# A change to a kernel

A Trainium2 kernel in raw Bass. Each change is traced through the code before it is run; then its result is given, and at the end why.

## The inputs

From the reference program:

~~~python
kernel_name = 'mk_adj_preln_d2_adj_r2_6bee4f'
~~~

The reference program's inputs, by name, type and shape:

~~~text
x: float32 [16, 512, 256]
adj: int32 [16, 512, 512]
L0_gnn_W1: float32 [256, 512]
L0_gnn_att_src1: float32 [4, 128]
L0_gnn_att_dst1: float32 [4, 128]
L0_gnn_b1: float32 [512]
L0_gnn_W2: float32 [512, 256]
L0_gnn_att_src2: float32 [1, 256]
L0_gnn_att_dst2: float32 [1, 256]
L0_gnn_b2: float32 [256]
L1_gnn_W: float32 [256, 256]
L1_gnn_a: float32 [512, 1]
~~~

## The kernel

This version passes the check below. Parts that the changes do not touch are left out, as marked.

~~~python
from contextlib import ExitStack
from typing import NamedTuple
import concourse.bass as bass
from concourse import mybir
P = 128
F32 = mybir.dt.float32
F32R = mybir.dt.float32r
BF16 = mybir.dt.bfloat16
I32 = mybir.dt.int32
ALU = mybir.AluOpType
ACT = mybir.ActivationFunctionType
AX = mybir.AxisListType
BATCHES = 16
NODES = 512
DIM = 256
HEADS = 4
HEAD_DIM = 128
WIDE = HEADS * HEAD_DIM
W1_WIDTH = WIDE + 32 + HEADS
NC = NODES // P
KC = DIM // P
EPS = 1e-5
SETTLED = {"after": 1, "front": 9, "back": 8, "tail": 2}
SLOPE = 0.2
FALL = 1.0 - SLOPE
GRAPHS = {"after": -1, "front": 0, "back": 1, "tail": 2}
class Graph(NamedTuple):
    n: object
    half: object
    slot: int
class Step:
    def __init__(self, t, even=None):
        self.t = t if even is None else even * 2 + (2 + t)
        self.looped = even is not None
        self.parity = t % 2
        def graph(back):
            if even is None:
                n = t - back
                return Graph(n, n // 2, n % 2) if 0 <= n < BATCHES else None
            m = 2 + t - back
            return Graph(even * 2 + m, even + m // 2, m % 2)
        self.after, self.front, self.back, self.tail = graph(-1), graph(0), graph(1), graph(2)
    def has(self, graph):
        return {"after": self.after, "front": self.front, "back": self.back, "tail": self.tail}[graph] is not None
def count_before(s, of):
    if s.looped:
        return s.t * sum(of.values()) + (of["after"] - of["back"] - 2 * of["tail"])
    return sum(of[g] * min(max(s.t - late, 0), BATCHES) for g, late in GRAPHS.items())
group1 = (slice(0, WIDE // 2), slice(WIDE // 2, W1_WIDTH))
class Ring:
    def __init__(self, *order):
        self.order = order
        self.of = {g: sum(c for _, graph, c in order if graph == g) for g in GRAPHS}
        assert sum(self.of.values()) % 2 == 0
    def before(self, s):
        n = count_before(s, self.of)
        return n, (self.of["after"] + self.of["back"]) % 2 if s.looped else n % 2
    def use(self, s, name, i=0):
        at = i
        for what, graph, count in self.order:
            if what == name:
                break
            if s.has(graph):
                at += count
        base, odd = self.before(s)
        return base + at, (odd + at) % 2
    def last(self, s, back):
        base, odd = self.before(s)
        return base - back, (odd + back) % 2
def older(use):
    return not isinstance(use, int) or use >= 2
TURN = Ring(("elu3", "back", 1), ("mask", "front", 2), ("hn1", "after", KC), ("elu0", "front", 1),
            ("elu1", "front", 1), ("hn2", "back", KC), ("elu2", "front", 1))
PROJ = Ring(("proj1", "front", 2 * NC), ("proj2", "back", NC), ("proj3", "back", NC))
SUMS = Ring(("sum3", "tail", 2), ("head0", "front", 2), ("sum2", "back", NC), ("head1", "front", 2),
            ("head2", "front", 2), ("head3", "front", 2))
WHOLE = Ring(("elu3", "back", 1), ("hn1", "after", KC), ("elu0", "front", 1), ("elu1", "front", 1),
             ("hn2", "back", KC), ("elu2", "front", 1))
ROWS = Ring(("shift3", "tail", 1), ("q3", "tail", 1), ("rows1", "front", 1), ("shift1", "front", 1),
            ("q1_0", "front", 1), ("rows2", "back", 1), ("shift2", "back", 1), ("q2", "back", 1),
            ("q1_1", "front", 1), ("q1_2", "front", 1), ("q1_3", "front", 1), ("rows3", "back", 1))
def steps(engine, step):
    for t in range(-1, 2):
        step(Step(t))
    with engine.Fori(0, (BATCHES - 4) // 2) as i:
        for t in range(2):
            step(Step(t, i))
    for t in range(BATCHES - 2, BATCHES + 2):
        step(Step(t))
def gat_block(nc, x, adj, W1, src1, dst1, b1, W2, src2, dst2, b2, W3, a3, out):
    with ExitStack() as ctx:
        def sb(name, shape, dt=F32):
            return ctx.enter_context(nc.sbuf_tensor(name, shape, dt))
        def bank(name):
            return ctx.enter_context(nc.psum_tensor(name, [P, 512], F32))
        def sem(name):
            return ctx.enter_context(nc.semaphore(name))
# ... lines 98 to 102 left out
        w2 = [sb(f"w2_{i}", [P, HEADS, DIM + 2], F32R) for i in range(2)]
# ... lines 104 to 106 left out
        minus_one = sb("minus_one", [P, 1])
# ... lines 108 to 113 left out
        mask = [sb(f"mask{s}", [P, NC, NODES], BF16) for s in range(2)]
# ... lines 115 to 139 left out
            def turned(self, c):
                if self.heads == 1:
                    return self.cols[:, c, :]
                return xl1_flat[:, c * W1_WIDTH + WIDE:c * W1_WIDTH + WIDE + P]
# ... lines 144 to 147 left out
        sc1, sc2, sc3 = Scores("1", HEADS), Scores("2", 1), Scores("3", 1)
        y1 = sb("y1", [P, NC, HEADS, HEAD_DIM + 1])
        xl2 = sb("xl2", [P, NC, DIM + 2])
        xl3 = sb("xl3", [P, NC, DIM + 2])
# ... lines 152 to 158 left out
        h2T = [sb(f"h2T_{i}", [P, HEADS, NODES], F32R) for i in range(2)]
# ... lines 160 to 200 left out
        hi_made, lo_made = sem("hi_made"), sem("lo_made")
# ... lines 202 to 205 left out
        cols_made = [sem(f"cols_made{i}") for i in range(3)]
        diag_made = [sem(f"diag_made{i}") for i in range(3)]
# ... lines 208 to 224 left out
        def spread(row):
            return row.to_broadcast([P, row.shape[1]])
        block = ctx.enter_context(nc.Block())
        @block.sync
        def _(sp):
            sp.dma_start(x_in[0][:], x_v[0]).then_inc(x_loaded[0], 16)
            sp.dma_start(w1_whole[:, :, 0:WIDE], W1.rearrange("(c p) n -> p c n", p=P)).then_inc(w1_loaded, 16)
            sp.dma_start(att1[:, 0, :], spread(src1.rearrange("(o h) f -> o (h f)", o=1))).then_inc(w1_loaded, 16)
            sp.dma_start(att1[:, 1, :], spread(dst1.rearrange("(o h) f -> o (h f)", o=1))).then_inc(w1_loaded, 16)
            sp.dma_start(adj_in[:], adj_v[0]).then_inc(adj_loaded, 16)
            sp.dma_start(w2_whole[:, :, 0:DIM], W2.rearrange("(c p) n -> p c n", p=P)).then_inc(w_loaded, 16)
            sp.dma_start(att2[:, 0, :], spread(src2)).then_inc(w_loaded, 16)
            sp.dma_start(att2[:, 1, :], spread(dst2)).then_inc(w_loaded, 16)
            sp.dma_start(w3_whole[:, :, 0:DIM], W3.rearrange("(c p) n -> p c n", p=P)).then_inc(w_loaded, 16)
            a3_v = a3.rearrange("(t f) o -> t (f o)", t=2)
            sp.dma_start(att3[:, 0, :], spread(a3_v[0:1, :])).then_inc(w_loaded, 16)
            sp.dma_start(att3[:, 1, :], spread(a3_v[1:2, :])).then_inc(w_loaded, 16)
            sp.dma_start(bias1[:], spread(b1.rearrange("(o n) -> o n", o=1))).then_inc(w_loaded, 16)
            sp.dma_start(bias2[:], spread(b2.rearrange("(o n) -> o n", o=1))).then_inc(w_loaded, 16)
            sp.dma_start(x_in[1][:], x_v[1]).then_inc(x_loaded[1], 16)
            def step(s):
                if s.front and s.after:
                    sp.wait_ge(mask_made, s.front.n + 1)
                    sp.dma_start(adj_in[:], adj_v[s.after.n]).then_inc(adj_loaded, 16)
                if s.tail:
                    sp.wait_ge(out_made, s.tail.n + 1)
                    sp.dma_start(out_v[s.tail.n], o[:]).then_inc(out_stored, 16)
                if s.front and (s.looped or s.t < BATCHES - 2):
                    sp.wait_ge(xb_made, s.front.n + 1)
                    sp.wait_ge(hn_made[0], s.front.n + 1)
                    sp.dma_start(x_in[s.front.slot][:], x_v[s.front.n + 2]).then_inc(x_loaded[s.front.slot], 16)
            steps(sp, step)
            sp.wait_ge(out_stored, 16 * BATCHES)
        @block.gpsimd
        def _(pool):
# ... lines 260 to 267 left out
            for lift in (0, 32):
                nc.gpsimd.affine_select(out=pick_f, in_=pick_f, compare_op=ALU.not_equal, fill=1.0, base=-lift,
                                        pattern=[[-1, HEADS], [0, P]], channel_multiplier=1).then_inc(pool_settled, 1)
                pool.wait_ge(pool_settled, 3 + lift // 32)
            nc.gpsimd.tensor_copy(pick[:], pick_f).then_inc(pool_consts, 1)
# ... lines 273 to 285 left out
            def split_weights():
                pool.wait_ge(w_hi_made, 1)
                nc.gpsimd.tensor_tensor(w1[1][:, :, 0:WIDE], w1_whole[:, :, 0:WIDE],
                                        w1[0][:, :, 0:WIDE].bitcast(F32), ALU.subtract).then_inc(features_split, 1)
                pool.wait_ge(w_hi_made, 2)
                for w, w_whole in ((w2, w2_whole), (w3, w3_whole)):
                    nc.gpsimd.tensor_tensor(w[1][:, :, 0:DIM], w_whole[:, :, 0:DIM], w[0][:, :, 0:DIM].bitcast(F32),
                                            ALU.subtract).then_inc(features_split, 1)
            def lesser(s, name, i, parts, at):
                use, b = WHOLE.use(s, name, i)
                pool.wait_ge(hi_made, use + 1)
                nc.gpsimd.tensor_tensor(parts[1][:, at, :], whole[b][:], parts[0][:, at, :].bitcast(F32), ALU.subtract
                                        ).then_inc(lo_made, 1)
            def step(s):
                if not s.looped and s.t == 0:
                    split_weights()
                if s.back:
                    lesser(s, "elu3", 0, h2T, 3)
                if s.front:
                    pool.wait_ge(r_made[0], s.front.n + 1)
                    for h in range(HEADS):
                        nc.gpsimd.tensor_tensor(
                            y1[:, :, h, 0:HEAD_DIM], xl1[:, :, h * HEAD_DIM:(h + 1) * HEAD_DIM],
                            y1[:, :, h, HEAD_DIM:HEAD_DIM + 1].to_broadcast([P, NC, HEAD_DIM]), ALU.mult
                        ).then_inc(y1_made, 1)
                if s.after:
                    rstd(s.after, 0, norm1)
                if s.tail:
                    use, _ = SUMS.use(s, "sum3", 1)
                    pool.wait_ge(sums_free, use + 1)
                    if s.looped or s.tail.n > 0:
                        pool.wait_ge(out_stored, s.tail.n * 16)
                    nc.gpsimd.tensor_tensor(o[:], small[:], xb[s.tail.slot][:], ALU.add).then_inc(out_made, 1)
                if s.front:
                    if s.tail:
                        pool.wait_ge(out_made, s.tail.n + 1)
                    if not s.looped and s.t == 0:
                        pool.wait_ge(w_loaded, 16 * 8)
                    pool.wait_ge(x_loaded[s.front.slot], s.front.half * 16 + 16)
                    nc.gpsimd.tensor_tensor(xb[s.front.slot][:], x_in[s.front.slot][:],
                                            bias2[:, None, :].to_broadcast([P, NC, DIM]), ALU.add
                                            ).then_inc(xb_made, 1)
                if s.after:
                    for c in range(KC):
                        lesser(s, "hn1", c, norm1.T, c)
                if s.back:
                    rstd(s.back, 1, norm2)
                if s.front:
                    lesser(s, "elu0", 0, h2T, 0)
                    lesser(s, "elu1", 0, h2T, 1)
                if s.back:
                    for c in range(KC):
                        lesser(s, "hn2", c, norm2.T, c)
                if s.front:
                    lesser(s, "elu2", 0, h2T, 2)
            steps(pool, step)
        @block.scalar
        def _(act):
            def from_proj(s, name, i, dst):
                use, b = PROJ.use(s, name, i)
                act.wait_ge(proj_full, use + 1)
                nc.scalar.copy(dst, proj_b[b][:, 0:dst.shape[-1]]).then_inc(proj_free, 1)
            def turned_whole(s, name, i, function, bias):
                use, b = TURN.use(s, name, i)
                act.wait_ge(turn_full, use + 1)
                use, k = WHOLE.use(s, name, i)
                if older(use):
                    act.wait_ge(lo_made, use - 1)
                nc.scalar.activation(whole[k][:], turn_b[b][:], function, bias=bias).then_inc(turn_free, 1)
            def turned_hi(s, name, i, parts, at):
                use, _ = TURN.use(s, name, i)
                act.wait_ge(turn_free, use + 1)
                nc.scalar.copy(parts[0][:, at, :], whole[WHOLE.use(s, name, i)[1]][:]).then_inc(hi_made, 1)
            def relu_of_row(s, b, name, which, sc):
                use, k = ROWS.use(s, "rows" + name)
                act.wait_ge(diag_made[which], b.n + 1)
                at = slice(sc.split_at, sc.split_at + sc.heads)
                nc.scalar.activation(relu_row[at, :], rows_b[k][at, :], ACT.Relu, bias=sc.neg[at, :]).then_inc(rows_free, 1)
            def q_row(s, b, name, which, sc):
                use, _ = ROWS.use(s, "rows" + name)
                at = slice(sc.split_at, sc.split_at + sc.heads)
                act.wait_ge(rows_free, use + 1)
                nc.scalar.activation(sc.split[at, :], relu_row[at, :], ACT.Exp, scale=-FALL)
                nc.scalar.activation(row[at, :], relu_row[at, :], ACT.Exp, scale=-FALL).then_inc(row_made[which], 1)
            def row3(s):
                use, k = ROWS.use(s, "rows3")
                act.wait_ge(diag_made[2], s.back.n + 1)
                nc.scalar.activation(sc3.split[0:1, :], rows_b[k][0:1, :], ACT.Identity, bias=sc3.neg[0:1, :]
                                     )
                nc.scalar.activation(row[0:1, :], rows_b[k][0:1, :], ACT.Identity, bias=sc3.neg[0:1, :]
                                     ).then_inc(rows_free, 1)
            def normalise(b, which, norm, src):
                act.wait_ge(shift_made[which], b.n + 1)
                for c in range(NC):
                    last = nc.scalar.activation(norm.out[:, c, :], src[:, c, :], ACT.Identity,
                                                scale=norm.rstd[:, c:c + 1], bias=norm.shift[:, c:c + 1])
                last.then_inc(hn_made[which], 1)
            def r_cols(s, name, which, sc, low):
                use, _ = ROWS.use(s, "shift" + name)
                act.wait_ge(rows_free, use + 1)
                nc.scalar.activation(sc.r[:], sc.rel[:], ACT.Exp, scale=FALL)
                nc.scalar.activation(low, sc.rel[:], ACT.Exp, scale=SLOPE).then_inc(r_made[which], 1)
            def elu_exp(h, use):
                act.wait_ge(sums_free, use + 1)
                nc.scalar.activation(ez[h % 2][:], z1[h % 2][:], ACT.Exp, bias=minus_one[:]).then_inc(ez_made, 1)
            def elu_turned(s, h):
                turned_whole(s, f"elu{h}", 0, ACT.Identity, minus_one[:])
                turned_hi(s, f"elu{h}", 0, h2T, h)
            def low_sums(s, a):
                use, b = SUMS.use(s, "sum3", a)
                act.wait_ge(sums_full, use + 1)
                nc.scalar.activation(small[:, 2 * a:2 * a + 2, :], sums_b[b][:].rearrange("p (c f) -> p c f", c=2),
                                     ACT.Copy, scale=SLOPE).then_inc(small_made, 1)
            def mask_turned(s, j):
                use, b = TURN.use(s, "mask", j)
                act.wait_ge(turn_full, use + 1)
                for k in range(2):
                    c = 2 * j + k
# ... lines 404 to 407 left out
            def exps3(s, c):
                act.wait_ge(expo_made, s.tail.n * NC + (c + 1))
                nc.scalar.activation(prob3[:, c, :], prob3[:, c, :], ACT.Exp, scale=keep[:, c:c + 1]).then_inc(e3_made, 1)
            def scale3(s, c):
                act.wait_ge(rz3_made, s.tail.n * NC + (c + 1))
                nc.scalar.activation(xl3[:, c, 0:DIM], xl3[:, c, 0:DIM], ACT.Copy, scale=rz3[:, c:c + 1]).then_inc(y3_made, 1)
            def proj1(s, c, halves=range(2)):
                for g in halves:
                    from_proj(s, "proj1", 2 * c + g, xl1[:, c, group1[g]])
            def round_weights():
                act.wait_ge(w1_loaded, 16 * 3)
                nc.scalar.copy(w1[0][:, :, 0:WIDE], w1_whole[:, :, 0:WIDE]).then_inc(w_hi_made, 1)
                act.wait_ge(w_loaded, 16 * 8)
                nc.scalar.copy(w2[0][:, :, 0:DIM], w2_whole[:, :, 0:DIM])
                nc.scalar.copy(w3[0][:, :, 0:DIM], w3_whole[:, :, 0:DIM]).then_inc(w_hi_made, 1)
            def step(s):
                if not s.looped and s.t == 0:
                    round_weights()
                if s.front:
                    if s.looped or s.t != 0:
                        act.wait_ge(y1_made, s.front.n * HEADS)
                    proj1(s, 0)
                if s.back:
                    elu_exp(3, SUMS.last(s, 1)[0])
                if s.front:
                    proj1(s, 1, range(0, 1))
                if s.tail:
                    use, b = ROWS.use(s, "q3")
                    act.wait_ge(rows_full, use + 1)
                    nc.scalar.activation(low_row[:], rows_b[b][:], ACT.Copy, scale=SLOPE).then_inc(low_row_made, 1)
                if s.front:
                    proj1(s, 1, range(1, 2))
                if s.tail:
                    exps3(s, 0)
                if s.front:
                    proj1(s, 2)
                if s.back:
                    turned_whole(s, "elu3", 0, ACT.Identity, minus_one[:])
                if s.tail:
                    exps3(s, 1)
                if s.front:
                    proj1(s, 3)
                if s.back:
                    turned_hi(s, "elu3", 0, h2T, 3)
                if s.tail:
                    exps3(s, 2)
                if s.front:
                    relu_of_row(s, s.front, "1", 0, sc1)
                if s.tail:
                    exps3(s, 3)
                if s.back:
                    from_proj(s, "proj2", 0, xl2[:, 0, :])
                if s.front:
                    q_row(s, s.front, "1", 0, sc1)
# ... lines 462 to 488 left out
                if s.back:
                    act.wait_ge(r_made[1], s.back.n + 1)
                    for c in range(NC):
                        nc.scalar.activation(xl2[:, c, 0:DIM], xl2[:, c, 0:DIM], ACT.Copy,
                                             scale=xl2[:, c, DIM:DIM + 1]).then_inc(y2_made, 1)
                if s.front:
                    elu_exp(0, SUMS.use(s, "head0", 1)[0])
                if s.after:
                    normalise(s.after, 0, norm1, x_in[s.after.slot])
                    for k in range(KC):
                        turned_whole(s, "hn1", k, ACT.Relu, 0.0)
                        turned_hi(s, "hn1", k, norm1.T, k)
                if s.front:
                    elu_turned(s, 0)
                    elu_exp(1, SUMS.use(s, "head1", 1)[0])
                if s.back:
                    normalise(s.back, 1, norm2, xb[s.back.slot])
                if s.front:
                    elu_turned(s, 1)
                    elu_exp(2, SUMS.use(s, "head2", 1)[0])
                if s.back:
                    for k in range(KC):
                        turned_whole(s, "hn2", k, ACT.Relu, 0.0)
                        turned_hi(s, "hn2", k, norm2.T, k)
                if s.back:
                    for c in range(NC):
                        from_proj(s, "proj3", c, xl3[:, c, :])
                if s.front:
                    elu_turned(s, 2)
                if s.back:
                    row3(s)
            act.wait_ge(pool_consts, 1)
            nc.scalar.activation(rz2[:], eps[:], ACT.Exp)
            steps(act, step)
        @block.vector
        def _(dve):
            settled = [0]
            def settle(instruction):
                settled[0] = settled[0] + 1
                instruction.then_inc(dve_settled, 1)
                dve.wait_ge(dve_settled, settled[0])
            nc.vector.memset(minus_one[:], -1.0)
            nc.vector.memset(ones[:], 1.0)
            for w in w1:
# ... lines 533 to 542 left out
            def weights_settle(instruction):
                prepared[0] += 1
                instruction.then_inc(w_settled, 1)
                dve.wait_ge(w_settled, prepared[0])
            def split_columns(parts, w_whole):
                weights_settle(nc.vector.tensor_copy(parts[0], w_whole))
                return nc.vector.tensor_tensor(parts[1], w_whole, parts[0].bitcast(F32), ALU.subtract)
            def prepare_w1():
                dve.wait_ge(w1_loaded, 16 * 3)
                for t in range(2):
                    part = prob3[:, 0:KC, :]
                    weights_settle(nc.vector.tensor_tensor(
                        part, w1_whole[:, :, 0:WIDE], att1[:, t, None, :].to_broadcast([P, KC, WIDE]), ALU.mult))
                    weights_settle(nc.vector.tensor_reduce(w1_whole[:, :, WIDE + 32 * t:WIDE + 32 * t + HEADS],
                                                           part.rearrange("p c (h f) -> p c h f", h=HEADS), AX.X, ALU.add))
                    at = slice(WIDE + 32 * t, WIDE + 32 * t + HEADS)
                    last = split_columns([w[:, :, at] for w in w1], w1_whole[:, :, at])
                last.then_inc(w1_ready, 1)
            def prepare_w2_w3():
                dve.wait_ge(w_loaded, 16 * 8)
                for w, w_whole, att, n in ((w2, w2_whole, att2, HEADS), (w3, w3_whole, att3, KC)):
                    for t in range(2):
                        part = prob3[:, 0:n, 0:DIM]
                        weights_settle(nc.vector.tensor_tensor(part, w_whole[:, :, 0:DIM],
                                                               att[:, t, None, :].to_broadcast([P, n, DIM]), ALU.mult))
                        weights_settle(nc.vector.tensor_reduce(w_whole[:, :, DIM + t:DIM + t + 1], part, AX.X, ALU.add))
                    split_columns([half[:, :, DIM:DIM + 2] for half in w], w_whole[:, :, DIM:DIM + 2])
                nc.vector.tensor_scalar(bias1[:], bias1[:], 1.0, None, ALU.add).then_inc(w_ready, 1)
            def half_moments(norm, src):
                for c in range(NC):
                    last = nc.vector.bn_stats(norm.halves[:, c, :], src[:, c, :])
                settle(last)
            def moments(which, norm):
                for c in range(NC):
                    last = nc.vector.bn_aggr(norm.stats[:, c, :], norm.halves[:, c, :])
                last.then_inc(var_made[which], 1)
            def rows_of(s, b, name, which, sc):
                use, k = ROWS.use(s, "rows" + name)
                dve.wait_ge(rows_full, use + 1)
                h = sc.heads
                settle(nc.vector.tensor_reduce(sc.neg[0:h, :], rows_b[k][0:h, :], AX.X, ALU.max, negate=True))
                if which < 2:
                    nc.vector.tensor_scalar(sc.neg[32:32 + h, :], sc.neg[0:h, :], -1.0, None, ALU.mult)
                nc.vector.tensor_scalar(sc.diag[0:h, 0:h], ident[0:h, 0:h], sc.neg[0:h, :], None, ALU.mult
                                        ).then_inc(diag_made[which], 1)
            def split(s, b, which, sc):
                if which < 2:
                    dve.wait_ge(row_made[which], b.n + 1)
                else:
                    use, _ = ROWS.use(s, "rows3")
                    dve.wait_ge(rows_free, use + 1)
                h, hi, lo = sc.heads, sc.split_at, 32 - sc.split_at
                nc.vector.tensor_tensor(sc.split[lo:lo + h, :], row[hi:hi + h, :], sc.split[hi:hi + h, :].bitcast(F32),
                                        ALU.subtract).then_inc(split_made[which], 1)
            def shifted(s, name, sc):
                use, k = ROWS.use(s, "shift" + name)
                dve.wait_ge(rows_full, use + 1)
                h = sc.heads
                nc.vector.tensor_tensor(sc.rel[:], sc.cols[:, :, 0:h],
                                        rows_b[k][:, None, 0:h].to_broadcast([P, NC, h]), ALU.add
                                        ).then_inc(rows_free, 1)
# ... lines 604 to 614 left out
            def head_weights(s, h, chunks=range(NC)):
                weights(s, s.front, f"q1_{h}", h, 0, sc1, prob1[h % 2], chunks)
            def head_out(h, a, uses):
                use, k = uses
                dve.wait_ge(sums_full, use + 1)
                S = sums_b[k][:, 0:258].rearrange("p (c f) -> p c f", c=2)
                settle(nc.vector.reciprocal(rz1[:, 2 * h + a, :], S[:, :, HEAD_DIM]))
                for c in range(2):
                    last = nc.vector.scalar_tensor_tensor(
                        out=z1[h % 2][:, 2 * a + c, :], in0=S[:, c, 0:HEAD_DIM], scalar=rz1[:, 2 * h + a, c:c + 1],
                        in1=bias1[:, h * HEAD_DIM:(h + 1) * HEAD_DIM], op0=ALU.mult, op1=ALU.add)
                last.then_inc(sums_free, 1)
            def elu_out(s, b, h):
                dve.wait_ge(ez_made, b.n * HEADS + (h + 1))
                if h == 2:
                    use, _ = TURN.use(s, "elu0")
                    dve.wait_ge(turn_full, use + 1)
                nc.vector.scalar_tensor_tensor(out=elu[h % 2][:], in0=ez[h % 2][:], scalar=1.0, in1=z1[h % 2][:],
                                               op0=ALU.min, op1=ALU.max).then_inc(elu_made, 1)
# ... lines 634 to 642 left out
            def weights3(s, c):
                n = s.tail.n * NC + (c + 1)
                dve.wait_ge(e3_made, n)
                nc.vector.scalar_tensor_tensor(out=prob3[:, c, :], in0=maskT[s.tail.slot][:, c, :],
                                               scalar=empty[:, c:c + 1], in1=prob3[:, c, :], op0=ALU.max,
                                               op1=ALU.mult, accum_out=z3[:, c:c + 1]).then_inc(prob_full[2], 1)
                dve.wait_ge(prob_full[2], n)
                nc.vector.reciprocal(rz3[:, c:c + 1], z3[:, c:c + 1]).then_inc(rz3_made, 1)
            def leaky_sums(s, a):
                use, k = SUMS.use(s, "sum3", a)
                dve.wait_ge(small_made, s.tail.n * 2 + (a + 1))
                nc.vector.tensor_tensor(small[:, 2 * a:2 * a + 2, :], small[:, 2 * a:2 * a + 2, :],
                                        sums_b[k][:].rearrange("p (c f) -> p c f", c=2), ALU.max
                                        ).then_inc(sums_free, 1)
            def columns(s, name, n, src, sc):
                use, _ = PROJ.use(s, "proj" + name, n - 1)
                dve.wait_ge(proj_free, use + 1)
                nc.vector.tensor_copy(sc.cols[:, :, 0:1], src[:, :, DIM:DIM + 1])
                last = nc.vector.tensor_copy(sc.cols[:, :, 32:33], src[:, :, DIM + 1:DIM + 2])
                last.then_inc(cols_made[int(name) - 1], 1)
            def step(s):
                begun = settled[0] = count_before(s, SETTLED)
                if s.back:
                    head_out(3, 1, SUMS.last(s, 1))
                if not s.looped and s.t == 0:
                    prepare_w2_w3()
                if s.tail:
                    use, k = ROWS.use(s, "shift3")
                    dve.wait_ge(rows_full, use + 1)
                    nc.vector.tensor_scalar(low_col[:], sc3.cols[:, :, 32], rows_b[k][:, 0:1], 0.0,
                                            ALU.subtract, ALU.max).then_inc(rows_free, 1)
                    dve.wait_ge(rows_free, use + 1)
                    nc.vector.tensor_scalar(keep[:], count[s.tail.slot][:], 1.0, None, ALU.min)
                    settle(nc.vector.tensor_scalar(low_col[:], low_col[:], -FALL, None, ALU.mult))
                    settle(nc.vector.tensor_scalar(empty[:], keep[:], -1.0, 1.0, ALU.mult, ALU.add))
                if s.tail:
                    use, k = ROWS.use(s, "q3")
                    dve.wait_ge(low_row_made, s.tail.n + 1)
                    for c in range(NC):
                        if c == 1 and s.back:
                            elu_out(s, s.back, 3)
                        nc.vector.scalar_tensor_tensor(out=prob3[:, c, :], in0=low_row[:], scalar=low_col[:, c:c + 1],
                                                       in1=rows_b[k][:], op0=ALU.add, op1=ALU.max
                                                       ).then_inc(expo_made, 1)
                    nc.vector.engine_nop().then_inc(rows_free, 1)
                elif s.back:
                    elu_out(s, s.back, 3)
                if s.tail:
                    weights3(s, 0)
                    weights3(s, 1)
                if s.front:
                    rows_of(s, s.front, "1", 0, sc1)
                if s.tail:
                    weights3(s, 2)
                    weights3(s, 3)
                if s.front:
                    use, _ = TURN.use(s, "mask", 1)
                    dve.wait_ge(turn_full, use + 1)
                    for c in range(NC):
                        own = mask[s.front.slot][:, c, c * P:(c + 1) * P]
                        last = nc.vector.tensor_tensor(own, own, ident_b[:], ALU.max)
                    settle(last)
                    split(s, s.front, 0, sc1)
                    shifted(s, "1", sc1)
                if s.after:
                    k = s.after.slot
                    dve.wait_ge(x_loaded[k], s.after.half * 16 + 16)
                    half_moments(norm1, x_in[k])
                if s.front:
                    head_weights(s, 0, range(0, 2))
                if s.after:
                    moments(0, norm1)
                if s.back:
                    columns(s, "2", NC, xl2, sc2)
                if s.front:
                    head_weights(s, 0, range(2, 4))
                if s.back:
                    rows_of(s, s.back, "2", 1, sc2)
                    split(s, s.back, 1, sc2)
                    shifted(s, "2", sc2)
                if s.tail:
                    leaky_sums(s, 0)
                if s.back:
                    weights(s, s.back, "q2", 0, 1, sc2, prob2, range(0, 2))
                if s.tail:
                    leaky_sums(s, 1)
# ... lines 729 to 752 left out
                if s.front:
                    head_out(1, 0, SUMS.use(s, "head1", 0))
                    head_out(1, 1, SUMS.use(s, "head1", 1))
                if s.back:
                    moments(1, norm2)
                if s.front:
                    head_weights(s, 3, range(0, 2))
                if s.front:
                    elu_out(s, s.front, 1)
                    head_out(2, 0, SUMS.use(s, "head2", 0))
                    head_weights(s, 3, range(2, 4))
                if s.front:
                    head_out(2, 1, SUMS.use(s, "head2", 1))
                if s.front:
                    elu_out(s, s.front, 2)
                if not s.looped and s.t == -1:
                    prepare_w1()
                if s.after:
                    k = s.after.slot
                    dve.wait_ge(adj_loaded, s.after.n * 16 + 16)
                    nc.vector.tensor_scalar(mask[k][:], adj_in[:], 0, None, ALU.is_gt).then_inc(mask_made, 1)
                if s.front:
                    head_out(3, 0, SUMS.use(s, "head3", 0))
                if s.back:
                    columns(s, "3", NC, xl3, sc3)
                    rows_of(s, s.back, "3", 2, sc3)
                    split(s, s.back, 2, sc3)
                assert s.looped or settled[0] - begun == sum(SETTLED[g] for g in SETTLED if s.has(g))
            steps(dve, step)
        @block.tensor
        def _(pe):
            def turn_bank(s, name, i=0):
                use, b = TURN.use(s, name, i)
                if older(use):
                    pe.wait_ge(turn_free, use - 1)
                return turn_b[b]
            def rows_bank(s, name):
                use, b = ROWS.use(s, name)
                if older(use):
                    pe.wait_ge(rows_free, use - 1)
                return rows_b[b]
            def turn_nodes(s, b, name, which, norm):
                pe.wait_ge(hn_made[which], b.n + 1)
                for k in range(KC):
                    T = turn_bank(s, name, k)
                    for c in range(NC):
                        last = nc.tensor.transpose(T[:, c * P:(c + 1) * P], norm.out[:, c, k * P:(k + 1) * P], ident[:])
                    last.then_inc(turn_full, 1)
            def project(s, name, i, parts, c, w, wait=None):
                use, b = PROJ.use(s, name, i)
                if older(use):
                    pe.wait_ge(proj_free, use - 1)
                n, depth = w[0][0].shape[-1], len(w[0])
                for k in range(depth):
                    if k == depth - 1 and wait:
                        wait()
                    for a, v in ((0, 0), (0, 1), (1, 0)):
                        last = nc.tensor.matmul(proj_b[b][:, 0:n], parts[a][:, k, c * P:(c + 1) * P], w[v][k],
                                                start=(k == 0 and a == 0 and v == 0), stop=(k == depth - 1 and a == 1))
                last.then_inc(proj_full, 1)
            def rows(s, b, name, which, sc):
                if which == 0:
                    use, _ = PROJ.use(s, "proj1", 2 * NC - 1)
                    pe.wait_ge(proj_free, use + 1)
                else:
                    pe.wait_ge(cols_made[which], b.n + 1)
                R = rows_bank(s, "rows" + name)
                for c in range(NC):
                    last = nc.tensor.transpose(R[:, c * P:(c + 1) * P], sc.turned(c), ident[:])
                last.then_inc(rows_full, 1)
            def shift(s, b, name, which, sc):
                pe.wait_ge(diag_made[which], b.n + 1)
                R = rows_bank(s, "shift" + name)
                nc.tensor.matmul(R[:, 0:sc.heads], ones[:], sc.diag[:, 0:sc.heads], start=True, stop=True
                                 ).then_inc(rows_full, 1)
            def spread_row(s, b, name, i, which, sc):
                pe.wait_ge(split_made[which], b.n + 1)
                R = rows_bank(s, name)
                nc.tensor.matmul(R[:], pick[:, i, :], sc.split[:], start=True, stop=True).then_inc(rows_full, 1)
            def weigh(s, name, i, j, per_bank, which, weight, of, n, y, d, scaled=None):
                use, k = SUMS.use(s, name, i)
                if j == 0 and older(use):
                    pe.wait_ge(sums_free, use - 1)
                for c in range(NC):
                    if d == 0:
                        pe.wait_ge(prob_full[which], of + (c + 1))
                        if scaled:
                            pe.wait_ge(scaled, of + (c + 1))
                    last = nc.tensor.matmul(sums_b[k][:, j * n:(j + 1) * n], weight[:, c, d * P:(d + 1) * P], y(c),
                                            start=(c == 0), stop=(c == NC - 1))
                if j == per_bank - 1:
                    last.then_inc(sums_full, 1)
            def head(s, h, a):
                if a == 0:
                    pe.wait_ge(y1_made, s.front.n * HEADS + (h + 1))
                for j in range(2):
                    weigh(s, f"head{h}", a, j, 2, 0, prob1[h % 2], s.front.n * (HEADS * NC) + h * NC, HEAD_DIM + 1,
                          lambda c: y1[:, c, h, :], 2 * a + j)
            def turn_elu(s, b, h):
                pe.wait_ge(elu_made, b.n * HEADS + (h + 1))
                T = turn_bank(s, f"elu{h}")
                for c in range(NC):
                    last = nc.tensor.transpose(T[:, c * P:(c + 1) * P], elu[h % 2][:, c, :], ident[:])
                last.then_inc(turn_full, 1)
            def proj1(s, c):
                for g in range(2):
                    project(s, "proj1", 2 * c + g, norm1.T, c, [[w[:, k, group1[g]] for k in range(KC)] for w in w1])
            def proj2(s, c):
                def elu3_ready():
                    use, _ = WHOLE.use(s, "elu3")
                    pe.wait_ge(lo_made, use + 1)
                project(s, "proj2", c, h2T, c, [[w[:, k, :] for k in range(HEADS)] for w in w2],
                        elu3_ready if c == 0 else None)
            def sum2(s, d):
                weigh(s, "sum2", d, 0, 1, 1, prob2, s.back.n * NC, DIM + 1, lambda c: xl2[:, c, 0:DIM + 1], d, y2_made)
            def sum3(s, d):
                weigh(s, "sum3", d // 2, d % 2, 2, 2, prob3, s.tail.n * NC, DIM, lambda c: xl3[:, c, 0:DIM], d, y3_made)
            def step(s):
                if s.front:
                    pe.wait_ge(lo_made, WHOLE.before(s)[0] - (3 + KC if s.looped or s.t > 1 else 3 * s.t))
                    if not s.looped and s.t == 0:
                        pe.wait_ge(w1_ready, 1)
                        pe.wait_ge(features_split, 1)
                if s.front:
                    proj1(s, 0)
                if s.tail:
                    shift(s, s.tail, "3", 2, sc3)
                    spread_row(s, s.tail, "q3", 0, 2, sc3)
                if s.front:
                    proj1(s, 1)
                    proj1(s, 2)
                if s.back:
                    turn_elu(s, s.back, 3)
                if s.front:
                    proj1(s, 3)
                    pe.wait_ge(mask_made, s.front.n + 1)
                    for j in range(2):
                        T = turn_bank(s, "mask", j)[:].bitcast(BF16)
                        for k in range(2):
                            for c in range(NC):
                                at = k * NODES + c * P
                                last = nc.tensor.transpose(T[:, at:at + P],
                                                           mask[s.front.slot][:, c, (2 * j + k) * P:(2 * j + k + 1) * P],
                                                           ident_b[:])
                        last.then_inc(turn_full, 1)
                    rows(s, s.front, "1", 0, sc1)
                if s.back:
                    if not s.looped and s.t == 1:
                        pe.wait_ge(w_ready, 1)
                        pe.wait_ge(features_split, 3)
                    pe.wait_ge(lo_made, WHOLE.before(s)[0])
                    proj2(s, 0)
                    proj2(s, 1)
# ... lines 906 to 940 left out
                if s.front:
                    head(s, 1, 0)
                    head(s, 1, 1)
                    spread_row(s, s.front, "q1_3", 3, 0, sc1)
                    turn_elu(s, s.front, 0)
                    head(s, 2, 0)
                    head(s, 2, 1)
                if s.front:
                    turn_elu(s, s.front, 1)
                if s.back:
                    turn_nodes(s, s.back, "hn2", 1, norm2)
                if s.front:
                    head(s, 3, 0)
                    head(s, 3, 1)
                if s.back:
                    use, _ = WHOLE.use(s, "hn2", KC - 1)
                    pe.wait_ge(lo_made, use + 1)
                    for c in range(NC):
                        project(s, "proj3", c, norm2.T, c, [[w[:, k, :] for k in range(KC)] for w in w3])
                if s.front:
                    turn_elu(s, s.front, 2)
                if s.back:
                    rows(s, s.back, "3", 2, sc3)
            pe.wait_ge(pool_consts, 2)
            steps(pe, step)
_INS = ["x", "adj", "L0_gnn_W1", "L0_gnn_att_src1", "L0_gnn_att_dst1", "L0_gnn_b1", "L0_gnn_W2",
        "L0_gnn_att_src2", "L0_gnn_att_dst2", "L0_gnn_b2", "L1_gnn_W", "L1_gnn_a"]
def kernel(**inputs):
    import numpy as _np
# ... lines 970 to 974 left out
    for name in _INS:
        a = _np.ascontiguousarray(inputs[name])
        arrays[f"in_{name}"] = a
        args.append(nc.dram_tensor(f"in_{name}", a.shape, _mybir.dt.from_np(a.dtype), kind="ExternalInput").ap())
    out = nc.dram_tensor("out_x", (BATCHES, NODES, DIM), F32, kind="ExternalOutput").ap()
# ... lines 980 to 983 left out
~~~

## The check

Each version is built for the chip and then run in the instruction-level simulator with its race detector on. The run must end, and the outputs must be finite and agree with the reference within bounds. A version can fail by a data race, a semaphore race, a deadlock, NaN or inf, wrong values, a read of memory that it has not written, or a refusal by the build. The simulator fills memory that was never written with NaN and refuses most reads of bytes that still belong to an earlier tile. The race detector takes semaphore waits and drains, with what follows from them, as order. Queue order serves between TensorE's matmuls and transposes, except in the row-tile case below; on another engine it does not order a compute instruction's write after an earlier compute instruction's read, whatever the distance. It also counts as data races, when nothing orders them, two engines on one PSUM bank and 32-partition quadrant, reads included; two matmuls from different row tiles of one tiling mode into one bank and quadrant; and two Pool instructions in which different Q7 cores both read or both write the same 16 partitions, the cores being counted from each operand's start partition. A wait on an engine's compute instruction covers its earlier compute instructions. Most reads of SBUF or PSUM bytes last written under another tensor's name are refused, padding included.

## Change 1, to the kernel above

~~~diff
--- before.py
+++ after.py
@@ -20,7 +20,7 @@
 NC = NODES // P
 KC = DIM // P
 EPS = 1e-5
-SETTLED = {"after": 1, "front": 9, "back": 8, "tail": 2}
+SETTLED = {"after": 1, "front": 10, "back": 6, "tail": 3}
 SLOPE = 0.2
 FALL = 1.0 - SLOPE
 GRAPHS = {"after": -1, "front": 0, "back": 1, "tail": 2}
@@ -64,21 +64,18 @@
                 at += count
         base, odd = self.before(s)
         return base + at, (odd + at) % 2
-    def last(self, s, back):
-        base, odd = self.before(s)
-        return base - back, (odd + back) % 2
 def older(use):
     return not isinstance(use, int) or use >= 2
-TURN = Ring(("elu3", "back", 1), ("mask", "front", 2), ("hn1", "after", KC), ("elu0", "front", 1),
-            ("elu1", "front", 1), ("hn2", "back", KC), ("elu2", "front", 1))
+TURN = Ring(("mask", "front", 2), ("hn1", "after", KC), ("elu0", "front", 1), ("elu1", "front", 1),
+            ("hn2", "back", KC), ("elu2", "front", 1), ("elu3", "front", 1))
 PROJ = Ring(("proj1", "front", 2 * NC), ("proj2", "back", NC), ("proj3", "back", NC))
 SUMS = Ring(("sum3", "tail", 2), ("head0", "front", 2), ("sum2", "back", NC), ("head1", "front", 2),
             ("head2", "front", 2), ("head3", "front", 2))
-WHOLE = Ring(("elu3", "back", 1), ("hn1", "after", KC), ("elu0", "front", 1), ("elu1", "front", 1),
-             ("hn2", "back", KC), ("elu2", "front", 1))
-ROWS = Ring(("shift3", "tail", 1), ("q3", "tail", 1), ("rows1", "front", 1), ("shift1", "front", 1),
+WHOLE = Ring(("hn1", "after", KC), ("elu0", "front", 1), ("elu1", "front", 1), ("hn2", "back", KC),
+             ("elu2", "front", 1), ("elu3", "front", 1))
+ROWS = Ring(("rows3", "tail", 1), ("shift3", "tail", 1), ("q3", "tail", 1), ("rows1", "front", 1), ("shift1", "front", 1),
             ("q1_0", "front", 1), ("rows2", "back", 1), ("shift2", "back", 1), ("q2", "back", 1),
-            ("q1_1", "front", 1), ("q1_2", "front", 1), ("q1_3", "front", 1), ("rows3", "back", 1))
+            ("q1_1", "front", 1), ("q1_2", "front", 1), ("q1_3", "front", 1))
 def steps(engine, step):
     for t in range(-1, 2):
         step(Step(t))
@@ -299,8 +296,6 @@
             def step(s):
                 if not s.looped and s.t == 0:
                     split_weights()
-                if s.back:
-                    lesser(s, "elu3", 0, h2T, 3)
                 if s.front:
                     pool.wait_ge(r_made[0], s.front.n + 1)
                     for h in range(HEADS):
@@ -338,6 +333,7 @@
                         lesser(s, "hn2", c, norm2.T, c)
                 if s.front:
                     lesser(s, "elu2", 0, h2T, 2)
+                    lesser(s, "elu3", 0, h2T, 3)
             steps(pool, step)
         @block.scalar
         def _(act):
@@ -369,7 +365,7 @@
                 nc.scalar.activation(row[at, :], relu_row[at, :], ACT.Exp, scale=-FALL).then_inc(row_made[which], 1)
             def row3(s):
                 use, k = ROWS.use(s, "rows3")
-                act.wait_ge(diag_made[2], s.back.n + 1)
+                act.wait_ge(diag_made[2], s.tail.n + 1)
                 nc.scalar.activation(sc3.split[0:1, :], rows_b[k][0:1, :], ACT.Identity, bias=sc3.neg[0:1, :]
                                      )
                 nc.scalar.activation(row[0:1, :], rows_b[k][0:1, :], ACT.Identity, bias=sc3.neg[0:1, :]
@@ -411,8 +407,8 @@
             def scale3(s, c):
                 act.wait_ge(rz3_made, s.tail.n * NC + (c + 1))
                 nc.scalar.activation(xl3[:, c, 0:DIM], xl3[:, c, 0:DIM], ACT.Copy, scale=rz3[:, c:c + 1]).then_inc(y3_made, 1)
-            def proj1(s, c, halves=range(2)):
-                for g in halves:
+            def proj1(s, c):
+                for g in range(2):
                     from_proj(s, "proj1", 2 * c + g, xl1[:, c, group1[g]])
             def round_weights():
                 act.wait_ge(w1_loaded, 16 * 3)
@@ -427,29 +423,20 @@
                     if s.looped or s.t != 0:
                         act.wait_ge(y1_made, s.front.n * HEADS)
                     proj1(s, 0)
-                if s.back:
-                    elu_exp(3, SUMS.last(s, 1)[0])
-                if s.front:
-                    proj1(s, 1, range(0, 1))
+                if s.tail:
+                    row3(s)
+                if s.front:
+                    proj1(s, 1)
+                    proj1(s, 2)
                 if s.tail:
                     use, b = ROWS.use(s, "q3")
                     act.wait_ge(rows_full, use + 1)
                     nc.scalar.activation(low_row[:], rows_b[b][:], ACT.Copy, scale=SLOPE).then_inc(low_row_made, 1)
                 if s.front:
-                    proj1(s, 1, range(1, 2))
+                    proj1(s, 3)
                 if s.tail:
                     exps3(s, 0)
-                if s.front:
-                    proj1(s, 2)
-                if s.back:
-                    turned_whole(s, "elu3", 0, ACT.Identity, minus_one[:])
-                if s.tail:
                     exps3(s, 1)
-                if s.front:
-                    proj1(s, 3)
-                if s.back:
-                    turned_hi(s, "elu3", 0, h2T, 3)
-                if s.tail:
                     exps3(s, 2)
                 if s.front:
                     relu_of_row(s, s.front, "1", 0, sc1)
@@ -510,13 +497,14 @@
                     for k in range(KC):
                         turned_whole(s, "hn2", k, ACT.Relu, 0.0)
                         turned_hi(s, "hn2", k, norm2.T, k)
+                if s.front:
+                    elu_turned(s, 2)
+                    elu_exp(3, SUMS.use(s, "head3", 1)[0])
                 if s.back:
                     for c in range(NC):
                         from_proj(s, "proj3", c, xl3[:, c, :])
                 if s.front:
-                    elu_turned(s, 2)
-                if s.back:
-                    row3(s)
+                    elu_turned(s, 3)
             act.wait_ge(pool_consts, 1)
             nc.scalar.activation(rz2[:], eps[:], ACT.Exp)
             steps(act, step)
@@ -654,19 +642,23 @@
                 nc.vector.tensor_tensor(small[:, 2 * a:2 * a + 2, :], small[:, 2 * a:2 * a + 2, :],
                                         sums_b[k][:].rearrange("p (c f) -> p c f", c=2), ALU.max
                                         ).then_inc(sums_free, 1)
-            def columns(s, name, n, src, sc):
-                use, _ = PROJ.use(s, "proj" + name, n - 1)
+            def columns(name, s, src, sc):
+                which = int(name) - 1
+                if which == 1:
+                    use, _ = PROJ.use(s, "proj2", NC - 1)
+                else:
+                    use = PROJ.before(s)[0] - 1
                 dve.wait_ge(proj_free, use + 1)
                 nc.vector.tensor_copy(sc.cols[:, :, 0:1], src[:, :, DIM:DIM + 1])
-                last = nc.vector.tensor_copy(sc.cols[:, :, 32:33], src[:, :, DIM + 1:DIM + 2])
-                last.then_inc(cols_made[int(name) - 1], 1)
+                nc.vector.tensor_copy(sc.cols[:, :, 32:33], src[:, :, DIM + 1:DIM + 2]).then_inc(cols_made[which], 1)
             def step(s):
                 begun = settled[0] = count_before(s, SETTLED)
-                if s.back:
-                    head_out(3, 1, SUMS.last(s, 1))
                 if not s.looped and s.t == 0:
                     prepare_w2_w3()
                 if s.tail:
+                    columns("3", s, xl3, sc3)
+                    rows_of(s, s.tail, "3", 2, sc3)
+                    split(s, s.tail, 2, sc3)
                     use, k = ROWS.use(s, "shift3")
                     dve.wait_ge(rows_full, use + 1)
                     nc.vector.tensor_scalar(low_col[:], sc3.cols[:, :, 32], rows_b[k][:, 0:1], 0.0,
@@ -679,14 +671,10 @@
                     use, k = ROWS.use(s, "q3")
                     dve.wait_ge(low_row_made, s.tail.n + 1)
                     for c in range(NC):
-                        if c == 1 and s.back:
-                            elu_out(s, s.back, 3)
                         nc.vector.scalar_tensor_tensor(out=prob3[:, c, :], in0=low_row[:], scalar=low_col[:, c:c + 1],
                                                        in1=rows_b[k][:], op0=ALU.add, op1=ALU.max
                                                        ).then_inc(expo_made, 1)
                     nc.vector.engine_nop().then_inc(rows_free, 1)
-                elif s.back:
-                    elu_out(s, s.back, 3)
                 if s.tail:
                     weights3(s, 0)
                     weights3(s, 1)
@@ -713,7 +701,7 @@
                 if s.after:
                     moments(0, norm1)
                 if s.back:
-                    columns(s, "2", NC, xl2, sc2)
+                    columns("2", s, xl2, sc2)
                 if s.front:
                     head_weights(s, 0, range(2, 4))
                 if s.back:
@@ -765,6 +753,7 @@
                     head_out(2, 1, SUMS.use(s, "head2", 1))
                 if s.front:
                     elu_out(s, s.front, 2)
+                    head_out(3, 0, SUMS.use(s, "head3", 0))
                 if not s.looped and s.t == -1:
                     prepare_w1()
                 if s.after:
@@ -772,11 +761,8 @@
                     dve.wait_ge(adj_loaded, s.after.n * 16 + 16)
                     nc.vector.tensor_scalar(mask[k][:], adj_in[:], 0, None, ALU.is_gt).then_inc(mask_made, 1)
                 if s.front:
-                    head_out(3, 0, SUMS.use(s, "head3", 0))
-                if s.back:
-                    columns(s, "3", NC, xl3, sc3)
-                    rows_of(s, s.back, "3", 2, sc3)
-                    split(s, s.back, 2, sc3)
+                    head_out(3, 1, SUMS.use(s, "head3", 1))
+                    elu_out(s, s.front, 3)
                 assert s.looped or settled[0] - begun == sum(SETTLED[g] for g in SETTLED if s.has(g))
             steps(dve, step)
         @block.tensor
@@ -858,31 +844,29 @@
                 for g in range(2):
                     project(s, "proj1", 2 * c + g, norm1.T, c, [[w[:, k, group1[g]] for k in range(KC)] for w in w1])
             def proj2(s, c):
-                def elu3_ready():
-                    use, _ = WHOLE.use(s, "elu3")
-                    pe.wait_ge(lo_made, use + 1)
-                project(s, "proj2", c, h2T, c, [[w[:, k, :] for k in range(HEADS)] for w in w2],
-                        elu3_ready if c == 0 else None)
+                project(s, "proj2", c, h2T, c, [[w[:, k, :] for k in range(HEADS)] for w in w2])
             def sum2(s, d):
                 weigh(s, "sum2", d, 0, 1, 1, prob2, s.back.n * NC, DIM + 1, lambda c: xl2[:, c, 0:DIM + 1], d, y2_made)
             def sum3(s, d):
                 weigh(s, "sum3", d // 2, d % 2, 2, 2, prob3, s.tail.n * NC, DIM, lambda c: xl3[:, c, 0:DIM], d, y3_made)
             def step(s):
                 if s.front:
-                    pe.wait_ge(lo_made, WHOLE.before(s)[0] - (3 + KC if s.looped or s.t > 1 else 3 * s.t))
+                    pe.wait_ge(lo_made, WHOLE.before(s)[0] - (HEADS + KC if s.looped or s.t > 1 else HEADS * s.t))
                     if not s.looped and s.t == 0:
                         pe.wait_ge(w1_ready, 1)
                         pe.wait_ge(features_split, 1)
                 if s.front:
                     proj1(s, 0)
                 if s.tail:
+                    rows(s, s.tail, "3", 2, sc3)
+                if s.front:
+                    proj1(s, 1)
+                if s.tail:
                     shift(s, s.tail, "3", 2, sc3)
+                if s.front:
+                    proj1(s, 2)
+                if s.tail:
                     spread_row(s, s.tail, "q3", 0, 2, sc3)
-                if s.front:
-                    proj1(s, 1)
-                    proj1(s, 2)
-                if s.back:
-                    turn_elu(s, s.back, 3)
                 if s.front:
                     proj1(s, 3)
                     pe.wait_ge(mask_made, s.front.n + 1)
@@ -952,15 +936,15 @@
                 if s.front:
                     head(s, 3, 0)
                     head(s, 3, 1)
+                if s.front:
+                    turn_elu(s, s.front, 2)
                 if s.back:
                     use, _ = WHOLE.use(s, "hn2", KC - 1)
                     pe.wait_ge(lo_made, use + 1)
                     for c in range(NC):
                         project(s, "proj3", c, norm2.T, c, [[w[:, k, :] for k in range(KC)] for w in w3])
                 if s.front:
-                    turn_elu(s, s.front, 2)
-                if s.back:
-                    rows(s, s.back, "3", 2, sc3)
+                    turn_elu(s, s.front, 3)
             pe.wait_ge(pool_consts, 2)
             steps(pe, step)
 _INS = ["x", "adj", "L0_gnn_W1", "L0_gnn_att_src1", "L0_gnn_att_dst1", "L0_gnn_b1", "L0_gnn_W2",
~~~

### Trace

1. Hunks in order.
- `SETTLED` becomes front 10, back 6, tail 3 (semaphore `dve_settled`).
- `Ring.last` goes. `TURN` and `WHOLE` move elu3 from first, "back", to last, "front". `ROWS` moves rows3 from last, "back", to first, "tail".
- Pool: `lesser(..."elu3"...)` moves to the end of the front step (`hi_made`, `lo_made`, h2T[1]).
- ACT: `row3` uses `s.tail` and runs after `proj1(s, 0)`; `elu_exp(3)` and `elu_turned(3)` move to the end of the front step; the proj1, low_row and exps3 interleave changes.
- DVE: `columns` is rewritten; columns 3, rows_of 3 and split 3 open the tail; `head_out(3, *)` and `elu_out(3)` finish the front.
- PE: `elu3_ready` goes; the opening `lo_made` offset changes; rows3, shift3 and q3 sit between proj1 chunks; turn_elu 2 precedes proj3 and turn_elu 3 follows it.

2. Does the settle count fit the assert? Front: rows_of 1, the mask diagonal 1, and head_out 4 x 2 = 8, giving 10. Tail: rows_of 3, `low_col`, `empty`, giving 3. The old back count of 8 loses head_out(3,1) and rows_of 3, giving 6. All moves are printed, so hidden settles keep their share. In the loop `count_before` is 20t + (1 - 6 - 6) = 20t - 11. At t=2 directly: after 3, front 20, back 6, tail 0 = 29 = 40 - 11. This agrees.

3. Ring parities. TURN sums to 10, WHOLE to 8, ROWS to 12, all even. For looped ROWS, base is 12t - 3 - 6 = 12t - 9, odd, and `(after + back) % 2` = 3 % 2 = 1. At t=2: front 12 + back 3 = 15 = 24 - 9. TURN and WHOLE have after 2 and back 2, parity 0, with bases 10t + 2 - 2 and 8t + 0. Consistent.

4. Is norm1.T complete at the front's first matmul? The wait is `WHOLE.before(s)[0] - (HEADS + KC ...)`. In a full step, elu0, elu1, hn2 x2, elu2, elu3 follow hn1, so 6 = 4 + 2. At t=1 the preceding step 0 has no back, so 4 follow, and `HEADS * s.t` = 4. At t=0 nothing follows and the term is 0. All increments come from Pool in the same order hn1, elu0, elu1, hn2, elu2, elu3.

5. Does dropping `elu3_ready` expose h2T chunk 3? The retained `pe.wait_ge(lo_made, WHOLE.before(s)[0])` before proj2 covers every use of the preceding step, and elu3 is now its last. In the other direction, ACT overwrites h2T chunk 3 after its own from_proj of proj2 has waited on proj_full, and Pool follows `hi_made`. Both directions are ordered.

6. ROWS protocol in a tail step, with r the use of rows3.
- PE rows3 waits `rows_free >= r-1`. DVE reads the bank after rows_full r+1 and increments `diag_made[2]`.
- ACT `row3` waits diag_made to tail.n+1, then frees to r+1. DVE `split` waits `rows_free` r+1, then increments split_made.
- PE shift3 (use r+1) waits r. DVE frees it to r+2 only after the split's wait, so ACT's and DVE's increments cannot swap.
- q3 (use r+2) takes rows3's bank and waits r+1. ACT reads it, then DVE after `low_row_made`; the nop frees it to r+3. rows1 (use r+3) waits r+2.
Each bank has one engine at a time and each wait value has one meaning. The free of the preceding q1_3 lies in `weights`, which is left out.

7. columns 3: which proj_free value? `PROJ.before(s)[0] - 1`, plus 1. The preceding step always has a back when this one has a tail, and its last PROJ uses are proj3. At t=2 that is 16 + 8 = 24; in the loop 16t - 8 = 24 as well. At t=17 it is 16 x 16 = 256, every use. Only ACT increments proj_free. The read bytes `xl3[:, :, DIM:DIM+2]` are written by from_proj under the same name, and scale3 touches only 0:DIM.
The next from_proj into xl3 comes after row3's wait on diag_made, so after these reads. DVE's low_col read of sc3.cols follows the columns write through rows_of's settle, and the next columns write follows later settles.

8. Single buffers of head 3. z1[1]: head_out(3,0) writes after elu_out(1) read it. Queue order does not serve on DVE, but head_out settles its reciprocal before writing, and a wait covers earlier instructions. ACT's elu_exp(1) read is covered because elu_out(1) waited ez_made.
ez[1]: elu_exp(3) waits sums_free of head3/1, incremented after elu_out(1) on DVE. The following elu_exp(1) waits for a later head_out, past elu_out(3).
elu[1]: elu_out(3) writes after PE's turn_elu(1) read. Its ez_made wait follows ACT's elu_exp(3), which follows elu_turned(1) with its turn_full wait. Ordered, with no explicit wait for h=3 needed.

9. sc3.split and row: ACT rewrites them in the next tail. PE's q3 read was covered by the low_row wait on rows_full, and DVE's split read by the next diag_made[2]. sc3.diag: shift3 finished before DVE's earlier rows_full wait. sc3.neg: the prior row3 was covered by split's rows_free wait. These hold.

10. Could the start of a tail step deadlock? PE: proj1(0), rows3, proj1(1), shift3, proj1(2), q3, proj1(3). ACT: proj1(0), row3, proj1(1), proj1(2), low_row, proj1(3), exps.
PE proj1(1) needs only ACT's proj1(0). shift3 needs DVE's diag. proj1(2) needs ACT proj1(1), after row3, which needs rows3 already issued. q3 needs split, which needs row3. proj1(3) needs ACT proj1(2), before low_row. DVE then waits for shift3 and low_row. No cycle.

11. The end of a front step. PE: head3, turn_elu 2, proj3, turn_elu 3. ACT: hn2, elu_turned 2, elu_exp 3, proj3, elu_turned 3. DVE: elu_out 2, head_out(3,0), mask, head_out(3,1), elu_out 3.
turn_elu 2 needs elu_out(2), from elu_exp(2), earlier on ACT. elu_exp 3 needs head_out(3,1), whose matmuls precede turn_elu 2. proj3's third chunk needs ACT's first proj3 copy, after elu_exp 3. elu_out 3 needs only elu_exp 3. turn_elu 3's bank waits for hn2's second use, freed earlier. DVE's mask needs an adj load that SP issues once the preceding step's mask is made. No cycle.

12. Mask transposes now open TURN: uses u and u+1 wait turn_free u-1 and u, that is elu2 and elu3 of the preceding step, both freed by ACT there.

13. Removed waits that others leaned on. ACT's early elu3 `lo_made` wait once tied it to Pool. Does `small` lose protection between Pool's output add and the next low_sums, notably at t=16 to 17? ACT's normalise of the back waits shift_made[1]; Pool calls rstd(back) after the tail add. The body of rstd is left out, but its place is printed. In front steps, the later whole waits on lo_made add cover.
ACT's end-of-step link to DVE through row3 is replaced by elu_turned(3), which follows elu_out(3).

14. The edges. t=16 has back and tail: rows3, shift3, q3, then hn2 and proj3. t=17 has only the tail and its columns read finished proj3. ez_made and elu_made count n*4 + h + 1 in the order 0 to 3. No operand changed engine or memory.

15. Nothing found fails. The riskiest new access is the DVE write of elu[1] and z1[1] for head 3 inside the same step, closed by the ez_made wait in elu_out and by the settle in head_out. Residual risk lies in the unprinted `weights` and lines 462 to 488. The forecast is a pass.

Verdict before the run: it passes the check (chance of passing: 86 in 100).

### Result

The version passed the check.

## Why change 1 passed

A near version deadlocked:

~~~text
DeadlockException: Deadlock detected!
simulate(): machine quiescent with 27 timeline(s) still parked — deadlock:
  core 0 I-1967: parked on SemWait { wait: SyncWait { sync_type: semaphore, id: 159, ant_name: Some("low_row_made"), wait_mode: sem_ge_reg, wait_value: None, wait_reg: Some("DVE_tmp_1964") }, receive_overhead_ns: 7 }
  core 0 I-258: parked on SemWait { wait: SyncWait { sync_type: semaphore, id: 152, ant_name: Some("r_made0"), wait_mode: sem_ge_reg, wait_value: None, wait_reg: Some("Pool_tmp_255") }, receive_overhead_ns: 35 }
[cut]
~~~

From that version to this one:

~~~diff
--- before.py
+++ after.py
@@ -408,6 +408,6 @@
                 act.wait_ge(rz3_made, s.tail.n * NC + (c + 1))
                 nc.scalar.activation(xl3[:, c, 0:DIM], xl3[:, c, 0:DIM], ACT.Copy, scale=rz3[:, c:c + 1]).then_inc(y3_made, 1)
-            def proj1(s, c, halves=range(2)):
-                for g in halves:
+            def proj1(s, c):
+                for g in range(2):
                     from_proj(s, "proj1", 2 * c + g, xl1[:, c, group1[g]])
             def round_weights():
@@ -427,5 +427,6 @@
                     row3(s)
                 if s.front:
-                    proj1(s, 1, range(0, 1))
+                    proj1(s, 1)
+                    proj1(s, 2)
                 if s.tail:
                     use, b = ROWS.use(s, "q3")
@@ -433,14 +434,8 @@
                     nc.scalar.activation(low_row[:], rows_b[b][:], ACT.Copy, scale=SLOPE).then_inc(low_row_made, 1)
                 if s.front:
-                    proj1(s, 1, range(1, 2))
+                    proj1(s, 3)
                 if s.tail:
                     exps3(s, 0)
-                if s.front:
-                    proj1(s, 2)
-                if s.tail:
                     exps3(s, 1)
-                if s.front:
-                    proj1(s, 3)
-                if s.tail:
                     exps3(s, 2)
                 if s.front:
~~~

Most fragile is the start of a tail step. PE now issues proj1(0), rows3, proj1(1), shift3, proj1(2), then `spread_row(s, s.tail, "q3", 0, 2, sc3)`. With b the PROJ base, proj1(2) takes uses b+4 and b+5. By `pe.wait_ge(proj_free, use - 1)` the second needs b+4, so ACT must first free use b+3, the second half of proj1(1). ACT does: the whole `proj1(s, 1)` stands before its q3 wait, `act.wait_ge(rows_full, use + 1)`.

The near version had only `proj1(s, 1, range(0, 1))` before that wait and `proj1(s, 1, range(1, 2))` after it. `proj_free` stops at b+3, PE waits for b+4 before q3, ACT waits for q3, and DVE waits for ACT: the message parks a wait on `low_row_made` with register `DVE_tmp_1964`. The register fits the loop, whose first trip, t=2, is the first tail step. The Pool wait on `r_made0` is likely downstream. PE's and ACT's entries are not in the shown part.

The kernel before the change had the same split on ACT; PE issued shift3 and q3 right after proj1(0), ahead of proj1(1), so nothing circled. The rule comes from the code: blocking waits in each engine's program order.

The trace in hindsight. The forecast was right. Step 10 decided it: "proj1(2) needs ACT proj1(1), after row3" is the very dependency that the near version broke, and "proj1(3) needs ACT proj1(2), before low_row" also recounts: uses b+6 and b+7 need b+5 and b+6. It did not say that the second half of proj1(1) is the tight one. Step 6 leaves the free of q1_3 to `weights`, and step 13 rests partly on the unprinted body of rstd. The pass settles both doubts for the simulator only; no chip run is shown.

To carry over. When a matmul that another engine awaits is moved behind projections sharing a two-bank ring, count, half by half, which bank frees the consumer issues before its own wait on that matmul; one free that those projections wait for, left behind the wait, closes a cycle.
